# A change to a kernel

A Trainium2 kernel in Tile. Each change is traced through the code before it is run; then its result is given, and at the end why.

## The inputs

From the reference program:

~~~python
kernel_name = 'mk_flamingo_gated_d2_seqx_r4_f7f0a2'
~~~

The reference program's inputs, by name, type and shape:

~~~text
x: float32 [8, 256, 256]
ctx_1024: float32 [8, 120, 256]
mask_Bx1x1xS2_ff0: float32 [8, 1, 1, 120]
g_xattn: float32 [2]
g_ffn: float32 [2]
L0_xattn_Wq: float32 [256, 256]
L0_xattn_bq: float32 [256]
L0_xattn_Wk: float32 [256, 256]
L0_xattn_bk: float32 [256]
L0_xattn_Wv: float32 [256, 256]
L0_xattn_bv: float32 [256]
L0_xattn_Wo: float32 [256, 256]
L0_xattn_bo: float32 [256]
L0_ffn_router_w: float32 [256, 8]
L0_ffn_w_gate: float32 [8, 256, 688]
L0_ffn_w_up: float32 [8, 256, 688]
L0_ffn_w_down: float32 [8, 688, 256]
L1_xattn_Wq: float32 [256, 256]
L1_xattn_bq: float32 [256]
L1_xattn_Wk: float32 [256, 256]
L1_xattn_bk: float32 [256]
L1_xattn_Wv: float32 [256, 256]
L1_xattn_bv: float32 [256]
L1_xattn_Wo: float32 [256, 256]
L1_xattn_bo: float32 [256]
L1_ffn_router_w: float32 [8, 256]
L1_ffn_w1_all: float32 [8, 256, 256]
L1_ffn_w2_all: float32 [8, 256, 256]
~~~

## The kernel

This version passes the check below.

~~~python
from contextlib import ExitStack
import concourse.bass as bass
import concourse.tile as tile
from concourse import mybir
from concourse.bass import ts
from concourse.masks import make_identity
from concourse._compat import with_exitstack
F32 = mybir.dt.float32
BF16 = mybir.dt.bfloat16
I32 = mybir.dt.int32
AF = mybir.ActivationFunctionType
ALU = mybir.AluOpType
AX = mybir.AxisListType
PSUM = bass.MemoryType.PSUM
DRAM = bass.MemoryType.DRAM
PE, SP = mybir.EngineType.PE, mybir.EngineType.SP
P = 128
D = 256
NC = D // P
B, S, SK = 8, 256, 120
H, DH = 16, 16
NT = B * S
NTT = NT // P
TB = S // P
TG = 4
NG = NTT // TG
QH = 4
NHG = H // QH
VW = DH + 1
E = 8
FF0, FF1 = 688, 256
NF0 = -(-FF0 // P)
NF1 = FF1 // P
BIG = 3.0e38
CAP = NT + P
NB = (2 * NT + E * (P - 1)) // P
@with_exitstack
def flamingo_block(ctx, tc, x, ctxT, mask, gates, colb, rowb,
                   wq0, wk0, wv0, wo0, r0, wg0, wu0, wd0,
                   wq1, wk1, wv1, wo1, r1, w11, w21, out):
    nc = tc.nc
    const = ctx.enter_context(tc.tile_pool(name="const", bufs=1))
    dram = ctx.enter_context(tc.tile_pool(name="dram", bufs=1, space=DRAM))
    small = ctx.enter_context(tc.tile_pool(name="small", bufs=4))
    xbuf = [dram.tile([E * CAP, D + 1], F32, tag=f"xbuf{l}", name=f"xbuf{l}") for l in range(2)]
    ybuf = [dram.tile([2 * NT + P, D], F32, tag=f"ybuf{l}", name=f"ybuf{l}") for l in range(2)]
    NQS = 4
    qd = [dram.tile([3, D, S], BF16, tag=f"qd{i}", name=f"qd{i}") for i in range(NQS)]
    kd = [dram.tile([3, D, B * SK], BF16, tag=f"kd{l}", name=f"kd{l}") for l in range(2)]
    md = dram.tile([3, B * SK], BF16, tag="md", name="md")
    zo = dram.tile([2, 3, H * S], BF16, tag="zo", name="zo")
    xs = [const.tile([P, D], F32, tag=f"x{t}", name=f"x{t}") for t in range(NTT)]
    for t in range(TB):
        nc.scalar.dma_start(xs[t], x[ts(t, P), :])
    colb_sb = const.tile([P, 2, 2, NC], F32, tag="colb", name="colb_sb")
    nc.scalar.dma_start(colb_sb.rearrange("p l w c -> p (l w c)"), colb)
    gates_sb = const.tile([P, 4], F32, tag="gates", name="gates_sb")
    nc.scalar.dma_start(gates_sb, gates.partition_broadcast(P))
    ident = const.tile([P, P], F32, tag="ident", name="ident")
    make_identity(nc, ident)
    identb = const.tile([P, P], BF16, tag="identb", name="identb")
    make_identity(nc, identb)
    rank = const.tile([P, E], F32, tag="rank", name="rank")
    for e in range(E):
        nc.gpsimd.memset(rank[:, e : e + 1], float(E - e))
    eps = const.tile([P, 1], F32, tag="eps", name="eps")
    nc.gpsimd.memset(eps, 1e-5)
    ones = const.tile([P, P], BF16, tag="ones", name="ones")
    nc.gpsimd.memset(ones, 1.0)
    tri = const.tile([P, P], BF16, tag="tri", name="tri")
    nc.gpsimd.memset(tri, 1.0)
    nc.gpsimd.affine_select(
        out=tri, in_=tri, pattern=[[1, P]], compare_op=ALU.is_gt,
        fill=0.0, base=0, channel_multiplier=-1,
    )
    def counting(shape, pattern, base, mult, name):
        i = const.tile(shape, I32, tag=name + "_i", name=name + "_i")
        nc.gpsimd.iota(i, pattern=pattern, base=base, channel_multiplier=mult)
        f = const.tile(shape, F32, tag=name, name=name)
        nc.vector.tensor_copy(f, i)
        return f
    region = counting([P, E], [[CAP, E]], P, 0, "region")
    steps = counting([P, NTT], [[P, NTT]], 0, 0, "steps")
    bidx = counting([P, NB], [[1, NB]], 0, 0, "bidx")
    pidx = counting([P, 1], [[0, 1]], 0, 1, "pidx")
    dests = counting([P, NTT, 2], [[P, NTT], [NT, 2]], 0, 1, "dests")
    padrow = const.tile([P, D + 1], F32, tag="padrow", name="padrow")
    nc.gpsimd.memset(padrow, 0.0)
    nc.vector.tensor_scalar(padrow[:, D : D + 1], pidx, float(2 * NT), None, ALU.add)
    tg = const.tile([P, 4], F32, tag="tg", name="tg")
    nc.scalar.activation(tg, gates_sb, AF.Tanh)
    bq4 = const.tile([P, 2, NC], F32, tag="bq4", name="bq4")
    nc.vector.tensor_scalar_mul(bq4, colb_sb[:, :, 0, :], 1.0 / DH ** 0.5)
    def moments(tiles, tag):
        n = len(tiles)
        mv = small.tile([P, n, 2], F32, tag="mv", name=f"mv_{tag}")
        for i, t in enumerate(tiles):
            st = small.tile([P, 6], F32, tag="st", name=f"st_{tag}_{i}")
            nc.vector.bn_stats(st, xs[t])
            nc.vector.bn_aggr(mv[:, i, :], st)
        r = small.tile([P, n], F32, tag="rstd", name=f"rstd_{tag}")
        nc.scalar.activation(r, mv[:, :, 1], AF.Ln, bias=eps)
        nc.scalar.activation(r, r, AF.Exp, scale=-0.5)
        u = small.tile([P, n], F32, tag="nwt", name=f"nwt_{tag}")
        nc.vector.scalar_tensor_tensor(u, mv[:, :, 1], 1e-5, r, ALU.add, ALU.mult)
        nc.vector.scalar_tensor_tensor(u, u, -0.5, r, ALU.mult, ALU.mult)
        nc.vector.scalar_tensor_tensor(r, u, 1.5, r, ALU.add, ALU.mult)
        return mv, r
    def attention(l, after_group):
        srcs = ((wq0, wk0, wv0, wo0, r0), (wq1, wk1, wv1, wo1, r1))[l]
        KS = 3 * 2 * DH + (3 if l == 0 else 0)
        KT = KS + 3
        order = (0, 1, 2, 0, 1, 0)
        with ExitStack() as st:
            def pool(name, bufs, **kw):
                return st.enter_context(tc.tile_pool(name=name, bufs=bufs, **kw))
            att = pool("att", 1)
            sps = pool("sps", 2, space=PSUM)
            tps_s = pool("stps", 2, space=PSUM)
            avp = pool("avp", 1, space=PSUM)
            tps = pool("tps", 2, space=PSUM)
            mms = pool("mms", 1, space=PSUM)
            def weight(pl, src, name, eng):
                w = pl.tile([P, NC, src.shape[1]], F32, tag=name, name=f"{name}{l}")
                eng.dma_start(w, src.rearrange("(c p) n -> p c n", p=P))
                return w
            kst = att.tile([KT, H, B * SK], BF16, tag="kst", name=f"kst{l}")
            nc.gpsimd.memset(kst[6 * DH :, :, :], 1.0)
            va = att.tile([SK, B, H * VW + DH - 1], F32, tag="va", name=f"va{l}")
            nc.gpsimd.memset(va[:, :, DH : H * VW : VW], 1.0)
            nc.gpsimd.memset(va[:, :, H * VW :], 0.0)
            qst = []
            for i in range(NQS):
                q_ = att.tile([KT, H, S], BF16, tag=f"qst{i}", name=f"qst{l}_{i}")
                nc.gpsimd.memset(q_[6 * DH :, :, :], 1.0)
                qst.append(q_)
            with tc.tile_pool(name="kv", bufs=1) as kv, tc.tile_pool(name="kvw", bufs=2) as kvw:
                wk = weight(kv, srcs[1], "wk", nc.sync)
                cT = weight(kv, ctxT, "ctxT", nc.sync)
                wv = weight(kv, srcs[2], "wv", nc.sync)
                wq = weight(att, srcs[0], "wq", nc.sync)
                bv = kv.tile([SK, D], F32, tag="bv", name=f"bv{l}")
                nc.sync.dma_start(bv, rowb[2 * l * D : (2 * l + 1) * D].partition_broadcast(SK))
                if l == 0:
                    for t in range(TB, NTT):
                        nc.scalar.dma_start(xs[t], x[ts(t, P), :])
                    zot = kv.tile([96, S], BF16, tag="zot", name="zot")
                    nc.gpsimd.memset(zot, 0.0)
                    nc.gpsimd.memset(zot[32:64], 1.0)
                    nc.gpsimd.memset(zot[64:96], 1.0)
                    for z in range(2):
                        for c in range(3):
                            nc.sync.dma_start(
                                zo[z, c].rearrange("(p n) -> p n", p=H), zot[64 * z : 64 * z + H, :]
                            )
                    mf = kv.tile([B, SK], F32, tag="mf", name="mf")
                    nc.sync.dma_start(mf, mask.rearrange("(b k) -> b k", b=B))
                    mr = kv.tile([B, SK], F32, tag="mr", name="mr")
                    nc.vector.tensor_scalar_mul(mr, mf, -1e9)
                    mp = kv.tile([B, 3, SK], BF16, tag="mp", name="mp")
                    for c in range(3):
                        nc.vector.tensor_copy(mp[:, c, :], mr)
                        if c < 2:
                            nc.vector.tensor_tensor(mr, mr, mp[:, c, :], ALU.subtract)
                        nc.sync.dma_start(md[c].rearrange("(b k) -> b k", b=B), mp[:, c, :])
                    mcol = att.tile([SK, B], F32, tag="mcol", name="mcol")
                    nc.sync.dma_start(mcol, mask.rearrange("(b k) -> k b", b=B))
                    nc.vector.tensor_scalar_mul(mcol, mcol, -1e9)
                    nc.sync.dma_start(
                        kst[6 * DH : KS], md[:, None, :].to_broadcast([3, H, B * SK])
                    )
                half = B * SK // 2
                for c in range(NC):
                    kf = kvw.tile([P, B * SK], F32, tag="kf", name=f"kf{l}_{c}")
                    for n in range(2):
                        ps = sps.tile([P, 512], F32, tag="s", name=f"kps{l}_{c}_{n}")
                        for kc in range(NC):
                            nc.tensor.matmul(
                                ps[:, :half], wk[:, kc, ts(c, P)], cT[:, kc, ts(n, half)],
                                start=(kc == 0), stop=(kc == NC - 1),
                            )
                        nc.scalar.activation(
                            kf[:, ts(n, half)], ps[:, :half], AF.Identity,
                            bias=colb_sb[:, l, 1, c : c + 1],
                        )
                    kp = kvw.tile([P, 3, B * SK], BF16, tag="kp", name=f"kp{l}_{c}")
                    kr = kvw.tile([P, B * SK], F32, tag="kr", name=f"kr{l}_{c}")
                    nc.vector.tensor_copy(kp[:, 0], kf)
                    nc.vector.tensor_tensor(kr, kf, kp[:, 0], ALU.subtract)
                    nc.vector.tensor_copy(kp[:, 1], kr)
                    nc.vector.tensor_tensor(kp[:, 2], kr, kp[:, 1], ALU.subtract)
                    nc.sync.dma_start(kd[l][:, ts(c, P), :].rearrange("j p n -> p j n"), kp)
                for i, j in enumerate(order):
                    nc.sync.dma_start(
                        kst[ts(i, DH)], kd[l][j].rearrange("(h d) n -> d h n", d=DH)
                    )
                for b in range(B):
                    ps = mms.tile([P, 512], F32, tag="mm", name=f"vps{l}_{b}")
                    for kc in range(NC):
                        nc.tensor.matmul(
                            ps[:SK, :D], cT[:, kc, ts(b, SK)], wv[:, kc, :],
                            start=(kc == 0), stop=(kc == NC - 1),
                        )
                    nc.vector.tensor_tensor(
                        va[:, b, : H * VW].rearrange("p (h d) -> p h d", h=H)[:, :, :DH],
                        ps[:SK, :D].rearrange("p (h d) -> p h d", h=H),
                        bv.rearrange("p (h d) -> p h d", h=H),
                        ALU.add,
                    )
            wo = weight(att, srcs[3], "wo", nc.sync)
            rw = weight(att, srcs[4], "rw", nc.sync)
            bo = att.tile([P, D], F32, tag="bo", name=f"bo{l}")
            nc.sync.dma_start(bo, rowb[(2 * l + 1) * D : (2 * l + 2) * D].partition_broadcast(P))
            nc.vector.tensor_scalar(bo, bo, tg[:, l : l + 1], None, ALU.mult)
            act2 = pool("act2", 2)
            qparts, sts, avs, cxs, mxs, nmT = {}, {}, {}, {}, {}, {}
            xnTs = {}
            def norm(b):
                mv, r = moments([b * TB + i for i in range(TB)], f"a{l}_{b}")
                pt = tps.tile([P, NC, S], F32, tag="tp", name=f"lnT{l}_{b}")
                for i in range(TB):
                    t = b * TB + i
                    xn = act2.tile([P, D], F32, tag="xn", name=f"xn{l}_{t}")
                    nc.vector.tensor_scalar(
                        xn, xs[t], mv[:, i, 0:1], r[:, i : i + 1], ALU.subtract, ALU.mult
                    )
                    nc.gpsimd.tensor_tensor(xs[t], xs[t], bo, ALU.add)
                    for c in range(NC):
                        nc.tensor.transpose(pt[:, c, ts(i, P)], xn[:, ts(c, P)], ident)
                xnT = act2.tile([P, NC, S], F32, tag="xnT", name=f"xnT{l}_{b}")
                nc.scalar.copy(xnT, pt)
                xnTs[b] = xnT
            def queries(b):
                xnT = xnTs.pop(b)
                ps = mms.tile([P, NC, S], F32, tag="mm", name=f"qps{l}_{b}")
                for c in range(NC):
                    for kc in range(NC):
                        nc.tensor.matmul(
                            ps[:, c, :], wq[:, kc, ts(c, P)], xnT[:, kc, :],
                            start=(kc == 0), stop=(kc == NC - 1),
                        )
                qf = act2.tile([P, NC, S], F32, tag="qf", name=f"qf{l}_{b}")
                for c in range(NC):
                    nc.scalar.activation(
                        qf[:, c, :], ps[:, c, :], AF.Identity,
                        bias=bq4[:, l, c : c + 1], scale=1.0 / DH ** 0.5,
                    )
                qp = act2.tile([P, 3, NC, S], BF16, tag="qp", name=f"qp{l}_{b}")
                qr = act2.tile([P, NC, S], F32, tag="qr", name=f"qr{l}_{b}")
                nc.vector.tensor_copy(qp[:, 0], qf)
                nc.gpsimd.tensor_tensor(qr, qf, qp[:, 0], ALU.subtract)
                nc.vector.tensor_copy(qp[:, 1], qr)
                nc.gpsimd.tensor_tensor(qp[:, 2], qr, qp[:, 1], ALU.subtract)
                d_, s_ = qd[b % NQS], qst[b % NQS]
                if l == 0 and b >= NQS:
                    nc.sync.dma_start(s_[6 * DH : KS].rearrange("p h q -> p (h q)"), zo[1])
                for j in range(3):
                    nc.sync.dma_start(d_[j].rearrange("(c p) q -> p c q", p=P), qp[:, j])
                for i, j in enumerate((0, 0, 0, 1, 1, 2)):
                    nc.sync.dma_start(s_[ts(i, DH)], d_[j].rearrange("(h d) q -> d h q", d=DH))
            def maxima(b, t, hg):
                if (t, hg) == (0, 0):
                    mxs[b] = small.tile([P, TB, H], F32, tag="mx", name=f"mx{l}_{b}")
                ps = sps.tile([P, 512], F32, tag="s", name=f"s{l}_{b}_{t}_{hg}")
                for j in range(QH):
                    h = hg * QH + j
                    nc.tensor.matmul(
                        ps[:, ts(j, SK)], qst[b % NQS][:KS, h, ts(t, P)], kst[:KS, h, ts(b, SK)],
                        start=True, stop=True,
                    )
                nc.vector.tensor_reduce(
                    mxs[b][:, t, ts(hg, QH)], ps[:, : QH * SK].rearrange("p (h k) -> p h k", h=QH),
                    AX.X, ALU.max,
                )
            def stack_maxima(b):
                mx = mxs.pop(b)
                nm = small.tile([P, TB, 3, H], BF16, tag="nm", name=f"nm{l}_{b}")
                nr = small.tile([P, TB, H], F32, tag="nr", name=f"nr{l}_{b}")
                nc.vector.tensor_scalar(nm[:, :, 0, :], mx, -1.0, None, ALU.mult)
                nc.vector.scalar_tensor_tensor(nr, mx, -1.0, nm[:, :, 0, :], ALU.mult, ALU.subtract)
                nc.vector.tensor_copy(nm[:, :, 1, :], nr)
                nc.vector.tensor_tensor(nm[:, :, 2, :], nr, nm[:, :, 1, :], ALU.subtract)
                pt = tps.tile([3 * H, S], BF16, tag="tp", name=f"nmp{l}_{b}")
                for t in range(TB):
                    nc.tensor.transpose(
                        pt[:, ts(t, P)], nm[:, t].rearrange("p j h -> p (j h)"), identb
                    )
                nt = act2.tile([3 * H, S], BF16, tag="nmT", name=f"nmT{l}_{b}")
                nc.scalar.copy(nt, pt)
                s_ = qst[b % NQS]
                for j in range(3):
                    nc.sync.dma_start(
                        s_[KS + j : KS + j + 1], nt[ts(j, H)]
                    )
                if l == 0:
                    nc.sync.dma_start(s_[6 * DH : KS].rearrange("p h q -> p (h q)"), zo[0])
            def probs(b, hg):
                pT = act2.tile([SK, QH, S], F32, tag="pT", name=f"pT{l}_{b}_{hg}")
                for n in range(2):
                    ps = tps_s.tile([P, 2, S], F32, tag="st", name=f"st{l}_{b}_{hg}_{n}")
                    for j in range(2):
                        h = hg * QH + 2 * n + j
                        nc.tensor.matmul(
                            ps[:SK, j, :], kst[:KT, h, ts(b, SK)], qst[b % NQS][:KT, h, :],
                            start=True, stop=True,
                        )
                    nc.scalar.activation(
                        pT[:, ts(n, 2), :], ps[:SK], AF.Exp,
                        bias=mcol[:, b : b + 1] if l == 0 else 0.0,
                    )
                sts[b, hg] = pT
            def weigh(b, hg):
                pT = sts.pop((b, hg))
                if hg % 2 == 0:
                    avs[b, hg // 2] = avp.tile([P, 2, S], F32, tag="av", name=f"av{l}_{b}_{hg}")
                av = avs[b, hg // 2]
                for j in range(QH):
                    h = hg * QH + j
                    nc.tensor.matmul(
                        av[ts(j, 32), hg % 2, :], va[:, b, h * VW : h * VW + 32], pT[:, j, :],
                        start=True, stop=True,
                    )
                if hg % 2 == 1:
                    a = act2.tile([P, 2, S], F32, tag="avs", name=f"avs{l}_{b}_{hg}", bufs=3)
                    nc.scalar.copy(a, avs.pop((b, hg // 2)))
                    avs[b, "s", hg // 2] = a
            def turn_back(b):
                a = [avs.pop((b, "s", n)) for n in range(2)]
                cx = act2.tile([P, TB, H, DH], F32, tag="cx", name=f"cx{l}_{b}")
                for t in range(TB):
                    pt = tps.tile([P, H, 32], F32, tag="tp", name=f"bk{l}_{b}_{t}")
                    for hg in range(NHG):
                        nc.tensor.transpose(
                            pt[:, ts(hg, QH), :].rearrange("p h d -> p (h d)"),
                            a[hg // 2][:, hg % 2, ts(t, P)], ident,
                        )
                    rd = small.tile([P, H, 1], F32, tag="rd", name=f"rd{l}_{b}_{t}")
                    nc.vector.reciprocal(rd, pt[:, :, DH : DH + 1])
                    nc.vector.tensor_tensor(
                        cx[:, t], pt[:, :, 0:DH], rd.to_broadcast([P, H, DH]), ALU.mult
                    )
                cxs[b] = cx
            def turn(b):
                cx = cxs[b].rearrange("p t h d -> p t (h d)")
                pt = tps.tile([P, NC, S], F32, tag="tp", name=f"ct{l}_{b}")
                for t in range(TB):
                    for c in range(NC):
                        nc.tensor.transpose(pt[:, c, ts(t, P)], cx[:, t, ts(c, P)], ident)
                cxT = act2.tile([P, NC, S], F32, tag="cxT", name=f"cxT{l}_{b}")
                nc.scalar.copy(cxT, pt)
                cxs[b] = cxT
            def project(b):
                cxT = cxs.pop(b)
                ps = mms.tile([P, TB, D], F32, tag="mm", name=f"ops{l}_{b}")
                for i in range(TB):
                    t = b * TB + i
                    for kc in range(NC):
                        nc.tensor.matmul(
                            ps[:, i, :], cxT[:, kc, ts(i, P)], wo[:, kc, :],
                            start=(kc == 0), stop=(kc == NC - 1),
                        )
                    nc.vector.scalar_tensor_tensor(
                        xs[t], ps[:, i, :], tg[:, l : l + 1], xs[t], ALU.mult, ALU.add
                    )
            r_ = router(l, rw, act2, tps, mms)
            GB = TG // TB
            last = None
            for i in range(-3, B + 2):
                def on(b, f, *a):
                    if 0 <= b < B:
                        f(b, *a)
                for j in range(NHG):
                    on(i, probs, j)
                    if j == 0:
                        on(i - 1, weigh, NHG - 1)
                    if j < 2:
                        on(i + 1, maxima, 1, 2 * j)
                        on(i + 1, maxima, 1, 2 * j + 1)
                    else:
                        on(i + 2, maxima, 0, 2 * (j - 2))
                        on(i + 2, maxima, 0, 2 * (j - 2) + 1)
                    if j == 0:
                        on(i + 3, norm)
                        if i >= 3 and i % GB == 1 and (i - 3) // GB < NG:
                            r_.norm((i - 3) // GB)
                    if j == 1:
                        on(i - 1, turn_back)
                        on(i + 3, queries)
                        if i >= 3 and i % GB == 1 and (i - 3) // GB < NG:
                            r_.choose((i - 3) // GB)
                    if j == 2:
                        on(i - 1, turn)
                        on(i + 1, stack_maxima)
                        if i >= 3 and i % GB == 1 and (i - 3) // GB < NG:
                            r_.place((i - 3) // GB)
                    if j == 3:
                        on(i - 1, project)
                    if j >= 1:
                        on(i, weigh, j - 1)
    def top1(v, m, oh, tag):
        nc.vector.tensor_reduce(m, v, AX.X, ALU.max)
        eq = small.tile([P, TG, E], F32, tag="eq", name=f"eq_{tag}")
        nc.vector.tensor_tensor(eq, v, m.to_broadcast([P, TG, E]), ALU.is_equal)
        nc.vector.tensor_tensor(eq, eq, rank[:, None, :].to_broadcast([P, TG, E]), ALU.mult)
        rm = small.tile([P, TG, 1], F32, tag="rm", name=f"rm_{tag}")
        nc.vector.tensor_reduce(rm, eq, AX.X, ALU.max)
        nc.vector.tensor_tensor(oh, eq, rm.to_broadcast([P, TG, E]), ALU.is_equal)
    msum, cws, scats = {}, {}, {0: [], 1: []}
    def free(later, earlier, why):
        for e in earlier:
            tc.declare_no_dep(later, e, reason=why)
    class router:
        def __init__(self, l, rw, act2, tps, mms):
            self.l, self.rw, self.act2, self.tps, self.mms = l, rw, act2, tps, mms
            self.xn, self.got = {}, {}
            msum[l] = const.tile([P, NG + 1, E], F32, tag=f"msum{l}", name=f"msum{l}")
            nc.vector.memset(msum[l][:, 0, :], 0.0)
            for e in range(E):
                nc.gpsimd.dma_start(xbuf[l][e * CAP : e * CAP + P, :], padrow)
        def norm(self, g):
            l, act2 = self.l, self.act2
            tiles = [g * TG + i for i in range(TG)]
            mv, r = moments(tiles, f"f{l}_{g}")
            xnT = act2.tile([P, NC, TG * P], F32, tag="xfT", name=f"xfT{l}_{g}", bufs=1)
            xrs = []
            for i, t in enumerate(tiles):
                xr = act2.tile([P, 2, D + 1], F32, tag=f"xr{i}", name=f"xr{l}_{t}", bufs=1)
                for k in range(2):
                    nc.vector.tensor_scalar(
                        xr[:, k, :D], xs[t], mv[:, i, 0:1], r[:, i : i + 1],
                        ALU.subtract, ALU.mult,
                    )
                nc.gpsimd.tensor_copy(xr[:, :, D], dests[:, t, :])
                xrs.append(xr)
            for i in range(0, TG, 2):
                pt = self.tps.tile([P, NC, 2 * P], F32, tag="tp", name=f"fT{l}_{g}_{i}")
                for n in range(2):
                    for c in range(NC):
                        nc.tensor.transpose(pt[:, c, ts(n, P)], xrs[i + n][:, 0, ts(c, P)], ident)
                nc.scalar.copy(xnT[:, :, i * P : (i + 2) * P], pt)
            self.xn[g] = xnT, xrs
        def choose(self, g):
            l, tag = self.l, f"{self.l}_{g}"
            xnT, xrs = self.xn.pop(g)
            ps = self.mms.tile([P, 512], F32, tag="mm", name=f"rps{tag}")
            for i in range(TG):
                for kc in range(NC):
                    nc.tensor.matmul(
                        ps[:, ts(i, E)], xnT[:, kc, ts(i, P)], self.rw[:, kc, :],
                        start=(kc == 0), stop=(kc == NC - 1),
                    )
            def s3(name, dt=F32):
                return small.tile([P, TG, E], dt, tag=name, name=f"{name}{tag}")
            def s1(name):
                return small.tile([P, TG, 1], F32, tag=name, name=f"{name}{tag}")
            v = s3("v")
            nc.vector.tensor_copy(v.rearrange("p t e -> p (t e)"), ps[:, : TG * E])
            m1, m2, oh1, oh2, v2 = s1("m1"), s1("m2"), s3("oh1"), s3("oh2"), s3("v2")
            if l == 0:
                m0, sm, rs = s1("m0"), s1("sm"), s1("rs")
                nc.vector.tensor_reduce(m0, v, AX.X, ALU.max)
                nc.vector.tensor_tensor(v, v, m0.to_broadcast([P, TG, E]), ALU.subtract)
                nc.scalar.activation(v, v, AF.Exp)
                nc.vector.tensor_reduce(sm, v, AX.X, ALU.add)
                nc.vector.reciprocal(rs, sm)
                nc.vector.tensor_tensor(v, v, rs.to_broadcast([P, TG, E]), ALU.mult)
            top1(v, m1, oh1, f"{tag}a")
            nc.vector.scalar_tensor_tensor(v2, oh1, -BIG, v, ALU.mult, ALU.add)
            top1(v2, m2, oh2, f"{tag}b")
            mf, run, mb, before = s3("mf"), s3("run"), s3("mb", BF16), s3("before", BF16)
            nc.vector.tensor_tensor(mf, oh1, oh2, ALU.add)
            nc.vector.tensor_copy(mb, mf)
            nc.vector.tensor_copy(run[:, 0, :], msum[l][:, g, :])
            for i in range(TG):
                dst = run[:, i + 1, :] if i + 1 < TG else msum[l][:, g + 1, :]
                nc.vector.tensor_tensor(dst, run[:, i, :], mf[:, i, :], ALU.add)
            nc.vector.tensor_copy(before, run)
            self.got[g] = xrs, m1, m2, oh1, oh2, mb, before
        def place(self, g):
            l, tag = self.l, f"{self.l}_{g}"
            xrs, m1, m2, oh1, oh2, mb, before = self.got.pop(g)
            pos = self.mms.tile([P, TG, E], F32, tag="mm", name=f"pos{tag}")
            pf = pos.rearrange("p t e -> p (t e)")
            nc.tensor.matmul(pf, tri, mb.rearrange("p t e -> p (t e)"), start=True, stop=False)
            nc.tensor.matmul(pf, ones, before.rearrange("p t e -> p (t e)"), start=False, stop=True)
            pe = small.tile([P, TG, E], F32, tag="pe", name=f"pe{tag}")
            nc.vector.tensor_tensor(pe, pos, region[:, None, :].to_broadcast([P, TG, E]), ALU.add)
            rows = small.tile([P, 2, TG, 1], I32, tag="rows", name=f"rows{tag}")
            rf = small.tile([P, 2, TG, 1], F32, tag="rf", name=f"rf{tag}")
            for k, oh in enumerate((oh1, oh2)):
                po = small.tile([P, TG, E], F32, tag="po", name=f"po{tag}_{k}")
                nc.vector.tensor_tensor(po, oh, pe, ALU.mult)
                nc.vector.tensor_reduce(rf[:, k], po, AX.X, ALU.add)
            nc.vector.tensor_copy(rows, rf)
            for i in range(TG):
                for k in range(2):
                    s = nc.gpsimd.indirect_dma_start(
                        out=xbuf[l], out_offset=bass.IndirectOffsetOnAxis(ap=rows[:, k, i, :], axis=0),
                        in_=xrs[i][:, k, :], in_offset=None,
                    )
                    scats[l].append(s)
            den = small.tile([P, TG, 1], F32, tag="den", name=f"den{tag}")
            cw = const.tile([P, 2, TG], F32, tag=f"cw{l}{g}", name=f"cw{tag}")
            c1, c2 = cw[:, 0, :, None], cw[:, 1, :, None]
            if l == 0:
                nc.vector.tensor_tensor(den, m1, m2, ALU.add)
                nc.vector.tensor_scalar_add(den, den, 1e-6)
                nc.vector.reciprocal(den, den)
                nc.vector.tensor_tensor(c1, m1, den, ALU.mult)
                nc.vector.tensor_tensor(c2, m2, den, ALU.mult)
            else:
                e2 = small.tile([P, TG, 1], F32, tag="e2", name=f"e2{tag}")
                nc.vector.tensor_tensor(e2, m2, m1, ALU.subtract)
                nc.scalar.activation(e2, e2, AF.Exp)
                nc.vector.tensor_scalar_add(den, e2, 1.0)
                nc.vector.reciprocal(c1, den)
                nc.vector.tensor_tensor(c2, e2, c1, ALU.mult)
            nc.vector.tensor_scalar_mul(cw, cw, tg[:, 2 + l : 3 + l])
            cws[l, g] = cw
    def layout(l, pool, ptag):
        def s(shape, name, dt=F32):
            return const.tile(shape, dt, tag=name, name=f"{name}_{l}")
        ps = pool.tile([P, 512], F32, tag=ptag, name=f"cnt{l}")
        tot = s([P, E], "tot", BF16)
        nc.vector.tensor_copy(tot, msum[l][:, NG, :])
        nc.tensor.matmul(ps[:, :E], ones, tot, start=True, stop=True)
        n = s([P, E], "n")
        nc.vector.tensor_copy(n, ps[:, :E])
        cmp = s([P, E, NTT], "cmp")
        nc.vector.tensor_tensor(
            cmp, n[:, :, None].to_broadcast([P, E, NTT]),
            steps[:, None, :].to_broadcast([P, E, NTT]), ALU.is_gt,
        )
        nb = s([P, E], "nb")
        nc.vector.tensor_reduce(nb, cmp, AX.X, ALU.add)
        end = nb
        for d in (1, 2, 4):
            nxt = s([P, E], f"end{d}")
            nc.vector.tensor_copy(nxt[:, :d], end[:, :d])
            nc.vector.tensor_tensor(nxt[:, d:], end[:, d:], end[:, : E - d], ALU.add)
            end = nxt
        off = s([P, E], "off")
        nc.vector.tensor_tensor(off, n, region, ALU.add)
        nc.vector.scalar_tensor_tensor(off, end, -float(P), off, ALU.mult, ALU.add)
        step = s([P, E], "step")
        nc.vector.tensor_tensor(step[:, : E - 1], off[:, 1:], off[:, : E - 1], ALU.subtract)
        nc.vector.memset(step[:, E - 1 :], 0.0)
        past = s([P, NB, E], "past")
        nc.vector.tensor_tensor(
            past, bidx[:, :, None].to_broadcast([P, NB, E]),
            end[:, None, :].to_broadcast([P, NB, E]), ALU.is_ge,
        )
        eb, row, tmp = s([P, NB], "eb"), s([P, NB], "row"), s([P, NB, E], "pastn")
        nc.vector.tensor_reduce(eb, past, AX.X, ALU.add)
        nc.vector.tensor_tensor(tmp, past, step[:, None, :].to_broadcast([P, NB, E]), ALU.mult)
        nc.vector.tensor_reduce(row, tmp, AX.X, ALU.add)
        nc.vector.scalar_tensor_tensor(row, bidx, float(P), row, ALU.mult, ALU.add)
        nc.vector.tensor_scalar(row, row, off[:, 0:1], None, ALU.add)
        live = s([P, NB], "live")
        nc.vector.tensor_scalar(live, eb, float(E), None, ALU.is_lt)
        blk_i = s([P, 2, NB], "blk_i", I32)
        nc.vector.tensor_tensor(blk_i[:, 1, :], row, live, ALU.mult)
        nc.vector.tensor_scalar(blk_i[:, 0, :], eb, float(E - 1), None, ALU.min)
        return blk_i
    def load_experts0(pool):
        wi = pool.tile([P, E, NC, 2 * FF0], F32, tag="wi", name="wi0")
        wd = pool.tile([P, E, NF0, D], F32, tag="wd", name="wd0")
        nfull = FF0 // P
        for e in range(E):
            nc.sync.dma_start(wi[:, e, :, :FF0], wg0[e].rearrange("(c p) f -> p c f", p=P))
            nc.scalar.dma_start(wi[:, e, :, FF0:], wu0[e].rearrange("(c p) f -> p c f", p=P))
            nc.sync.dma_start(
                wd[:, e, :nfull, :], wd0[e, : nfull * P, :].rearrange("(c p) d -> p c d", p=P)
            )
            nc.scalar.dma_start(wd[: FF0 - nfull * P, e, nfull, :], wd0[e, nfull * P :, :])
        return wi, wd
    def load_experts1(pool):
        wi = pool.tile([P, E, NC, FF1], F32, tag="wi", name="wi1")
        wd = pool.tile([P, E, NF1, D], F32, tag="wd", name="wd1")
        for e in range(E):
            nc.sync.dma_start(wi[:, e], w11[e].rearrange("(c p) f -> p c f", p=P))
            nc.sync.dma_start(wd[:, e], w21[e].rearrange("(c p) d -> p c d", p=P))
        return wi, wd
    def experts(l, blk_i, weights, wk, big3, tps, mms):
        ff, nf = ((FF0, NF0), (FF1, NF1))[l]
        why = "computed on the chip within these bounds"
        def fetch(b):
            r = nc.values_load(blk_i[0:1, 1, b : b + 1], engines=[SP], min_val=0,
                               max_val=E * CAP - P, skip_runtime_bounds_check_because=why)
            xg = wk.tile([P, D + 1], F32, tag="xg", name=f"xg{l}_{b}", bufs=4)
            nc.sync.dma_start(xg, xbuf[l][bass.ds(r, P), :])
            return xg
        def turn_x(b, xg):
            pt = tps.tile([P, 512], F32, tag="xt", name=f"xt{l}_{b}")
            for c in range(NC):
                nc.tensor.transpose(pt[:, ts(c, P)], xg[:, ts(c, P)], ident)
            xT = wk.tile([P, NC, P], F32, tag="xgT", name=f"xgT{l}_{b}")
            nc.scalar.copy(xT.rearrange("p c q -> p (c q)"), pt[:, :D])
            dest = wk.tile([P, 1], I32, tag="dest", name=f"dest{l}_{b}", bufs=6)
            nc.vector.tensor_copy(dest, xg[:, D : D + 1])
            return xT, dest
        def hidden(b, xT, e):
            wi = weights[0]
            width = wi.shape[3]
            ps = big3.tile([P, 3, 512], F32, tag="h", name=f"h{l}_{b}")
            for n0 in range(0, width, 512):
                m = min(512, width - n0)
                for kc in range(NC):
                    nc.tensor.matmul(
                        ps[:, n0 // 512, :m], xT[:, kc, :],
                        wi[:, bass.ds(e, 1), kc, n0 : n0 + m].rearrange("p e n -> p (e n)"),
                        start=(kc == 0), stop=(kc == NC - 1),
                    )
            pf = ps.rearrange("p a b -> p (a b)")
            h = wk.tile([P, ff], F32, tag="hh", name=f"hh{l}_{b}")
            sg = wk.tile([P, ff], F32, tag="sg", name=f"sg{l}_{b}")
            if l == 0:
                nc.scalar.activation(sg, pf[:, :ff], AF.Silu)
                nc.vector.tensor_tensor(h, pf[:, ff : 2 * ff], sg, ALU.mult)
            else:
                nc.scalar.activation(sg, pf[:, :ff], AF.Relu)
                nc.vector.tensor_tensor(h, sg, sg, ALU.mult)
            return h
        def turn_h(b, h):
            pt = tps.tile([P, 2, 512], F32, tag="ht", name=f"ht{l}_{b}", bufs=1)
            pf = pt.rearrange("p a b -> p (a b)")
            for f in range(nf):
                n = min(P, ff - f * P)
                nc.tensor.transpose(pf[:n, ts(f, P)], h[:, f * P : f * P + n], ident)
            hT = wk.tile([P, nf, P], F32, tag="hT", name=f"hT{l}_{b}")
            hf = hT.rearrange("p f q -> p (f q)")
            half = (nf // 2) * P
            full = (ff // P) * P
            nc.scalar.copy(hf[:, :half], pf[:, :half])
            nc.vector.tensor_copy(hf[:, half:full], pf[:, half:full])
            if full < ff:
                nc.vector.tensor_copy(hf[: ff - full, full:], pf[: ff - full, full : full + P])
            return hT
        def down(b, hT, e, dest):
            wd = weights[1]
            ps = mms.tile([P, 512], F32, tag="y", name=f"y{l}_{b}")
            for f in range(nf):
                n = min(P, ff - f * P)
                nc.tensor.matmul(
                    ps[:, :D], hT[:n, f, :],
                    wd[:n, bass.ds(e, 1), f, :].rearrange("p e n -> p (e n)"),
                    start=(f == 0), stop=(f == nf - 1),
                )
            yt = wk.tile([P, D], F32, tag="yt", name=f"yt{l}_{b}", bufs=3)
            nc.scalar.copy(yt, ps[:, :D])
            nc.gpsimd.indirect_dma_start(
                out=ybuf[l], out_offset=bass.IndirectOffsetOnAxis(ap=dest, axis=0),
                in_=yt, in_offset=None,
            )
        xgs, xTs, hs, hTs, es, dests_ = {}, {}, {}, {}, {}, {}
        AHEAD = 3
        for b in range(min(AHEAD, NB)):
            xgs[b] = fetch(b)
        for b in range(NB + 2):
            if b + AHEAD < NB:
                xgs[b + AHEAD] = fetch(b + AHEAD)
            if b == 0:
                xTs[0], dests_[0] = turn_x(0, xgs.pop(0))
            if b < NB:
                es[b] = nc.values_load(blk_i[0:1, 0, b : b + 1], engines=[PE], min_val=0,
                                       max_val=E - 1, skip_runtime_bounds_check_because=why)
                hs[b] = hidden(b, xTs.pop(b), es[b])
            if b + 1 < NB:
                xTs[b + 1], dests_[b + 1] = turn_x(b + 1, xgs.pop(b + 1))
            if 0 <= b - 1 < NB:
                hTs[b - 1] = turn_h(b - 1, hs.pop(b - 1))
            if 0 <= b - 2 < NB:
                down(b - 2, hTs.pop(b - 2), es.pop(b - 2), dests_.pop(b - 2))
    def combine(l, g, wk):
        ys = []
        for k in range(2):
            yk = wk.tile([P, TG, D], F32, tag=f"yk{k}", name=f"yk{l}_{g}_{k}")
            nc.sync.dma_start(
                yk, ybuf[l][k * NT + g * TG * P : k * NT + (g + 1) * TG * P, :]
                .rearrange("(t p) d -> p t d", p=P)
            )
            ys.append(yk)
        for i in range(TG):
            t = g * TG + i
            for k in range(2):
                nc.vector.scalar_tensor_tensor(
                    xs[t], ys[k][:, i, :], cws[l, g][:, k, i : i + 1], xs[t], ALU.mult, ALU.add
                )
            if l == 1:
                nc.sync.dma_start(out[ts(t, P), :], xs[t])
    def moe(l, load):
        with (
            tc.tile_pool(name="mw", bufs=1) as mw,
            tc.tile_pool(name="mact", bufs=2) as mact,
            tc.tile_pool(name="mps3", bufs=1, space=PSUM) as ps3,
            tc.tile_pool(name="mps2", bufs=2, space=PSUM) as ps2,
            tc.tile_pool(name="mps1", bufs=1, space=PSUM) as ps1,
        ):
            ws = load(mw)
            experts(l, layout(l, ps1, "y"), ws, mact, ps3, ps2, ps1)
        with tc.tile_pool(name="cmb", bufs=2) as cmb:
            for g in range(NG):
                combine(l, g, cmb)
    for l in range(2):
        attention(l, None)
        moe(l, (load_experts0, load_experts1)[l])
def kernel(**inputs):
    import numpy as np
    import concourse.bacc as bacc
    from concourse.bass_utils import run_bass_kernel_spmd
    a = {k: np.asarray(v) for k, v in inputs.items()}
    def cols(v):
        return v.reshape(NC, P).T
    arrays = {
        "x": a["x"].reshape(NT, D),
        "ctxT": a["ctx_1024"].reshape(B * SK, D).T,
        "mask": a["mask_Bx1x1xS2_ff0"].reshape(B * SK),
        "gates": np.concatenate([a["g_xattn"], a["g_ffn"]]),
        "colb": np.concatenate(
            [cols(a[f"L{l}_xattn_b{w}"]) for l in range(2) for w in "qk"], axis=1
        ),
        "rowb": np.concatenate([a[f"L{l}_xattn_b{w}"] for l in range(2) for w in "vo"]),
    }
    for w in "qkvo":
        arrays[f"w{w}0"] = a[f"L0_xattn_W{w}"]
        arrays[f"w{w}1"] = a[f"L1_xattn_W{w}"].T
    arrays["r0"] = a["L0_ffn_router_w"]
    arrays["wg0"] = a["L0_ffn_w_gate"]
    arrays["wu0"] = a["L0_ffn_w_up"]
    arrays["wd0"] = a["L0_ffn_w_down"]
    arrays["r1"] = a["L1_ffn_router_w"].T
    arrays["w11"] = a["L1_ffn_w1_all"]
    arrays["w21"] = a["L1_ffn_w2_all"]
    arrays = {f"in_{k}": np.ascontiguousarray(v) for k, v in arrays.items()}
    nc = bacc.Bacc("TRN2", target_bir_lowering=False, num_devices=1)
    aps = {
        k[3:]: nc.dram_tensor(k, v.shape, mybir.dt.from_np(v.dtype), kind="ExternalInput").ap()
        for k, v in arrays.items()
    }
    out = nc.dram_tensor("out", (NT, D), F32, kind="ExternalOutput").ap()
    with tile.TileContext(nc, schedule_with_timeline_sim=True) as tc:
        flamingo_block(tc, out=out, **aps)
    r = run_bass_kernel_spmd(nc, [arrays], core_ids=[0])
    return r.results[0]["out"].reshape(B, S, D)
~~~

## The check

Each version is built for the chip and then run in the instruction-level simulator with its race detector on. The run must end, and the outputs must be finite and agree with the reference within bounds. A version can fail by a data race, a semaphore race, a deadlock, NaN or inf, wrong values, a read of memory that it has not written, or a refusal by the build. The simulator fills memory that was never written with NaN and refuses most reads of bytes that still belong to an earlier tile. Tile gives a tile its slot at its first write; tiles of one tag take their slots in the order in which the code first writes them, while other ready work may be reordered; a deadlock over slots is found when the kernel is built. The race detector takes semaphore waits and drains, with what follows from them, as order. Queue order serves between TensorE's matmuls and transposes, except in the row-tile case below; on another engine it does not order a compute instruction's write after an earlier compute instruction's read, whatever the distance. It also counts as data races, when nothing orders them, two engines on one PSUM bank and 32-partition quadrant, reads included; two matmuls from different row tiles of one tiling mode into one bank and quadrant; and two Pool instructions in which different Q7 cores both read or both write the same 16 partitions, the cores being counted from each operand's start partition. A wait on an engine's compute instruction covers its earlier compute instructions. Most reads of SBUF or PSUM bytes last written under another tensor's name are refused, padding included.

## Change 1, to the kernel above

~~~diff
--- before.py
+++ after.py
@@ -408,7 +408,7 @@
     msum, cws, scats = {}, {}, {0: [], 1: []}
     def free(later, earlier, why):
         for e in earlier:
-            tc.declare_no_dep(later, e, reason=why)
+            tc.declare_no_dep(later.ins, e.ins, reason=why)
     class router:
         def __init__(self, l, rw, act2, tps, mms):
             self.l, self.rw, self.act2, self.tps, self.mms = l, rw, act2, tps, mms
@@ -498,6 +498,7 @@
                         out=xbuf[l], out_offset=bass.IndirectOffsetOnAxis(ap=rows[:, k, i, :], axis=0),
                         in_=xrs[i][:, k, :], in_offset=None,
                     )
+                    free(s, scats[l], "the rows that two scatters write are different")
                     scats[l].append(s)
             den = small.tile([P, TG, 1], F32, tag="den", name=f"den{tag}")
             cw = const.tile([P, 2, TG], F32, tag=f"cw{l}{g}", name=f"cw{tag}")
@@ -648,10 +649,13 @@
                 )
             yt = wk.tile([P, D], F32, tag="yt", name=f"yt{l}_{b}", bufs=3)
             nc.scalar.copy(yt, ps[:, :D])
-            nc.gpsimd.indirect_dma_start(
+            s = nc.gpsimd.indirect_dma_start(
                 out=ybuf[l], out_offset=bass.IndirectOffsetOnAxis(ap=dest, axis=0),
                 in_=yt, in_offset=None,
             )
+            free(s, done, "the rows that two scatters write are different, or nobody reads them")
+            done.append(s)
+        done = []
         xgs, xTs, hs, hTs, es, dests_ = {}, {}, {}, {}, {}, {}
         AHEAD = 3
         for b in range(min(AHEAD, NB)):
~~~

### Trace

1. The diff, hunk by hunk.
   - `free` now calls `tc.declare_no_dep(later.ins, e.ins, reason=why)`. It touches no buffer and had no caller before.
   - In `place`, each scatter into `xbuf[l]` is freed from every scatter already in `scats[l]`.
   - In `down`, the scatter into `ybuf[l]` gets the name `s`, is freed from all in `done`, and is appended. `done = []` is made per `experts` call. No shape, tag, bank or operand changes.

2. Names. `done = []` runs in the body of `experts` after `def down` but before the loop that calls `down`, so the closure finds it. `scats` is keyed 0 and 1 and starts empty, so the first call frees nothing. At `free(s, scats[l], ...)` the append comes after, so no scatter is paired with itself. Names close here.

3. Do two `xbuf` scatters ever name one row? The row is `pe = pos + region`, picked by a one-hot. `region` is 128 + 2176·e, since `CAP` is 2048 + 128. `pos` sums `tri` over earlier tokens in the tile plus `ones` over `before`, so it is the rank of the token within its expert. With g=0, i=0 ranks start at 0; with g=3, the last token's rank is at most 2047, giving row 2175 within the expert's region. `oh1` and `oh2` choose different experts. Rows are distinct across all 32 scatters of one layer's first four groups, so the first stated reason holds by actual address.

4. Pad rows. `padrow` goes to rows e·2176 to e·2176+127, below every scatter's row. These DMAs are not in `scats`, so their orders are untouched. The source `xr{i}` has `bufs=1`, and its reuse still waits for the scatters that read it. This place closes by address.

5. Do two `ybuf` scatters name one row? Real rows carry `dests` = token + k·2048, each once. Pad rows carry 4096 + p, from `padrow[:, D]`. Which blocks contain pad rows? `NB` = (4096 + 8·127)//128 = 5112//128 = 39. Live blocks number sum(ceil(n_e/128)), from 32 to 39. The rest have `eb` = 8, so `live` = 0 and `row·live` = 0: each fetches `xbuf` rows 0 to 127, the pads of expert 0. Every such dead block scatters to rows 4096..4223 of `ybuf`, all 128 of them.

6. How many dead blocks? The live count is 32 plus total padding over 128. Eight experts with roughly 64 pads each give about 36 live, hence about three dead: 36, 37, 38. First blocks of experts also carry pads. An expert with n_e = 500 has nb = 4 and 12 pads, with destinations 4212..4223, overlapping a dead block's rows.

7. Does anything else order those scatters? `yt` has `bufs=3`, so the copy for block 38 waits until scatter 35 has released its slot. That orders b against b+3, not b against b+1 or b+2. Blocks 36, 37, 38 use three different slots. `dest` has `bufs=6`, which is looser. The copies on ScalarE and the matmuls order only the sources: scatter 37 waits for its own `yt`, not for scatter 36 to land. The Pool queue issues them in turn, but the Trainium skill's DMA page says two DMAs through the same engine or queue are not ordered, and only the completion semaphore gives that.

8. Does the second reason, "or nobody reads them", excuse this? `combine` reads rows k·2048 to k·2048+2047, so indeed rows 4096 and above are unread, and values stay right. The check, however, counts unordered writes to the same DRAM bytes, not only harmful ones. The edge just removed between scatter 37 and scatter 36 was the one that ordered them.

9. Remaining places. In `combine`, reads of `ybuf` still need every earlier scatter landed; how Tile keeps earlier writers once the chain is cut is not in the printed lines. SBUF and PSUM space is unchanged, and the slot order is unchanged, so nothing new can form a cycle.

10. Weighing. The `xbuf` half stands by address. The `ybuf` half leaves adjacent tail blocks writing the same 128 pad rows with no wait between them, whenever at least two blocks are dead, which the likely routing counts give in both layers. Finite values would remain correct. The forecast is a data race on the pad rows of `ybuf`; doubt remains about the exact routing counts and how the detector treats a declared absence of dependency.

Verdict before the run: it fails with a data race (chance of passing: 25 in 100).

### Result

The version failed with a data race.

~~~text
RaceCondition: Single-core race (core 0)
WRITE(ybuf0_65) without proper synchronization with prior op WRITE(ybuf0_65) that updates DMASW3_49 to 176, but this WRITE only waited on DMASW3_49 >= 160. Both are SDMA packets (numbered per (queue, engine) ring, over the whole run, in the order their producers registered them): prior is packet #83 on SWDGE queue 0 (qPoolDynamic) engine 0; current is packet #84 on SWDGE queue 0 (qPoolDynamic) engine 0: same ring (engine 0), but no packet from #83 up to (not including) #84 carries DMB or WB, and a bit on the later packet itself orders nothing before it. Remedy: DMB or WB on the earlier packet  [cut]
Prior Instruction I-4480 :  PL DMACopy wait:S[Activation_49]>=311 out=[dt.float32@ybuf0_65_set:[[256, 4224], [1, 256]]] in=[dt.float32@yt0_35_4476_set:[[256, 128], [1, 256]], dt.int32@dest0_35_4319_set:[[1, 128], [1, 1]], R[Pool_last_index_4478]] queue=qPoolDynamic mode=Copy oob_is_err=True cce_op=AluOpType.bypass single_packet=False ant_dge_precooked=False  update:S[DMASW3_49]+=16
Current Instruction I-4517 :  PL DMACopy wait:S[Activation_49]>=314 out=[dt.float32@ybuf0_65_set:[[256, 4224], [1, 256]]] in=[dt.float32@yt0_36_4513_set:[[256, 128], [1, 256]], dt.int32@dest0_36_4368_set:[[1, 128], [1, 1]], R[Pool_last_index_4515]] queue=qPoolDynamic mode=Copy oob_is_err=True cce_op=AluOpType.bypass single_packet=False ant_dge_precooked=False  update:S[DMASW4_49]+=16
Current In
~~~

## Trying a fix

Steps 5 to 8 found this fault: scatters I-4480 (yt0_35) and I-4517 (yt0_36) share pad rows of ybuf0, and the second waited only for DMASW3_49 >= 160, not 176. The freeing in `down` exposed it. Giving each block its own pad rows makes that freeing true.

~~~diff
--- before.py
+++ after.py
@@ -44,5 +44,5 @@
     small = ctx.enter_context(tc.tile_pool(name="small", bufs=4))
     xbuf = [dram.tile([E * CAP, D + 1], F32, tag=f"xbuf{l}", name=f"xbuf{l}") for l in range(2)]
-    ybuf = [dram.tile([2 * NT + P, D], F32, tag=f"ybuf{l}", name=f"ybuf{l}") for l in range(2)]
+    ybuf = [dram.tile([2 * NT + NB * P, D], F32, tag=f"ybuf{l}", name=f"ybuf{l}") for l in range(2)]
     NQS = 4
     qd = [dram.tile([3, D, S], BF16, tag=f"qd{i}", name=f"qd{i}") for i in range(NQS)]
@@ -599,5 +599,9 @@
             nc.scalar.copy(xT.rearrange("p c q -> p (c q)"), pt[:, :D])
             dest = wk.tile([P, 1], I32, tag="dest", name=f"dest{l}_{b}", bufs=6)
-            nc.vector.tensor_copy(dest, xg[:, D : D + 1])
+            shift = wk.tile([P, 1], F32, tag="shift", name=f"shift{l}_{b}")
+            nc.vector.tensor_scalar(
+                shift, xg[:, D : D + 1], float(2 * NT), float(b * P), ALU.is_ge, ALU.mult
+            )
+            nc.vector.tensor_tensor(dest, xg[:, D : D + 1], shift, ALU.add)
             return xT, dest
         def hidden(b, xT, e):
@@ -654,5 +658,5 @@
                 in_=yt, in_offset=None,
             )
-            free(s, done, "the rows that two scatters write are different, or nobody reads them")
+            free(s, done, "the rows that two scatters write are different, pad rows included")
             done.append(s)
         done = []
~~~

Pad row p of block b now goes to 4096 + 128·b + p, at most 9087 of 9088 rows; real rows stay below 4096. All freed scatters then differ by address. The new [P, 1] tile costs little SBUF. The doubt left is whether `combine` waits for every freed writer, and whether shared completion semaphores stay ordered; the layer 0 fetches of `xbuf`, freed alike, were apparently passed before this message, which favours a pass. Chance of passing: 82 in 100.

The patched version passed the check.

The fetches of `xbuf` that the try calls "freed alike" were not freed: `free` is called only between scatters, and the fetches keep their waits. The run confirms that the check accepts the freed scatters once each block has its own pad rows; the patched version was not run on a chip. The patch cures the fault for the check: no wait returns, and the freeing in `place` and `down` stays. It gives up space, since each `ybuf` grows from 4224 to 9088 rows, and adds two VectorE instructions in place of one copy per block. No other place needs mending.

## Why change 1 failed

Declaring two writes independent is sound for this race detector only if their bytes differ or something else orders them, whether or not anybody reads them. The check's rules give this: only waits and drains, with what follows from them, count as order here. The Trainium skill's DMA page agrees that a shared ring does not order two data writes. Before the change, Tile's write-after-write dependency on `ybuf` ordered every pair of scatters. Zero pad inputs yield zeros in both layers, and `combine` reads only rows 0 to 4095.

On a chip. Only the checker objects to this; by the code and the pages no harm to the result on a chip follows (not run).

The trace in hindsight. Steps 5 to 8 decided it, and they hold.

Step 4 is false in "below every scatter's row": expert 7's pads start at 15232, above expert 0's first scatter row, 128. Each expert's pads lie below its own scatter rows but above those of the earlier experts; the disjointness stands.

Step 6's "36, 37, 38" was a guess from average padding; the message names blocks 35 and 36, and neither their rows nor the routing counts are printed.

The first result settles the doubt in step 10 about the detector: the declared independence leaves a pair unordered. Step 9 left open how Tile keeps earlier writers for `combine`; the patched version keeps both uses of `free` and passed, so that order held in the simulator.

To carry over. When a change declares scatters independent, compute the destination rows of padding and idle blocks as well as the real ones. That nobody reads a shared row does not make two unordered writes to it acceptable to this race detector.
